# Adapter, masked attention, feed-forward, routed branch and stencil update over samples

A Trainium2 kernel in Tile, and a series of changes to it. Each change is traced through the code, then its result is given.

The kernel pushes 16 samples through eight generator chains: `prepare`, `project`, `weigh`, `attend`, `enter`, `feed`, `end` and `step`, with `divide` added twice per sample. `Flow.run` emits one segment at a time: among the chains whose gate is open and whose estimated start has come, it takes the one with the lowest position. Marks in `done` are the gates that keep a writer of a reused buffer behind the emitted readers of the old contents. Apart from the attention sums in `c_c`, tensor engine results pass through seven PSUM banks that `misc` takes and `free` gives back. The attention bias arrives as `side` tiles in three slots, four heads to a quad and four quads to a sample, with the mask added by an accumulating copy from the gpsimd queue.

## The inputs

The reference program's inputs, by name, type and shape:

~~~text
x: float32 [16, 256, 256]
itok_B_0_15: int32 [16]
itok_B_34_63: int32 [16]
fside_Bx16xSxS_0: float32 [16, 16, 256, 256]
itok_B_0_2: int32 [16]
condB_dt: float32 [16]
mask_Bx1xSxS_bk0: bool [16, 1, 256, 256]
L0_cond_down_W: float32 [64, 256]
L0_cond_down_b: float32 [64]
L0_cond_up_W: float32 [256, 64]
L0_cond_up_b: float32 [256]
L0_cond_expert_W: float32 [16, 64, 64]
L0_cond_expert_b: float32 [16, 64]
L0_cond_domain_emb: float32 [16, 64]
L0_cond_ln_gamma: float32 [256]
L0_cond_ln_beta: float32 [256]
L1_cond_W_ada: float32 [256, 512]
L1_cond_b_ada: float32 [512]
L1_cond_Wq: float32 [256, 256]
L1_cond_bq: float32 [256]
L1_cond_Wk: float32 [256, 256]
L1_cond_bk: float32 [256]
L1_cond_Wv: float32 [256, 256]
L1_cond_bv: float32 [256]
L1_cond_Wo: float32 [256, 256]
L1_cond_bo: float32 [256]
L1_cond_W1: float32 [256, 1024]
L1_cond_b1: float32 [1024]
L1_cond_W2: float32 [1024, 256]
L1_cond_b2: float32 [256]
L1_cond_g2: float32 [256]
L1_cond_beta2: float32 [256]
L2_cond_w1_nr: float32 [256, 256]
L2_cond_b1_nr: float32 [256]
L2_cond_w2_nr: float32 [256, 256]
L2_cond_b2_nr: float32 [256]
L2_cond_w1_tsr: float32 [256, 256]
L2_cond_b1_tsr: float32 [256]
L2_cond_w2_tsr: float32 [256, 256]
L2_cond_b2_tsr: float32 [256]
L2_cond_w1_sr: float32 [256, 512]
L2_cond_b1_sr: float32 [512]
L2_cond_w2_sr: float32 [512, 256]
L2_cond_b2_sr: float32 [256]
L2_cond_w3_sr: float32 [256, 256]
L2_cond_b3_sr: float32 [256]
L2_cond_gamma: float32 [256]
L2_cond_beta: float32 [256]
L3_cond_A_grid: float32 [2, 256, 256]
L3_cond_B_grid: float32 [3, 256, 256]
~~~

## The kernel

This version passes the check below. Parts that the changes do not touch are left out, as marked.

~~~python
import math
from contextlib import ExitStack
import numpy as np
import concourse.bass as bass
import concourse.tile as tile
from concourse import mybir
from concourse._compat import with_exitstack
from concourse.masks import make_identity
F32 = mybir.dt.float32
BF16 = mybir.dt.bfloat16
I32 = mybir.dt.int32
U8 = mybir.dt.uint8
AF = mybir.ActivationFunctionType
ALU = mybir.AluOpType
PSUM = bass.MemoryType.PSUM
P = 128
B, S, D = 16, 256, 256
NC = S // P
E, A = 16, 64
H, HD = 16, 16
F = 1024
NF = F // P
EPS = 1e-5
MASKED = -(2.0**100)
TWO_PI = 2.0 * math.pi
def _two_pi_parts():
    parts, rest = [], TWO_PI
    for bits in (11, 11):
        unit = 2.0 ** (math.floor(math.log2(rest)) - bits + 1)
        parts.append(math.floor(rest / unit) * unit)
        rest -= parts[-1]
    return [*parts, float(np.float32(rest))]
# ... lines 33 to 43 left out
def _columns():
    half = D // 2
    step = np.float32(-math.log(10000.0) / (half - 1))
    c = np.zeros((P, 4), np.float32)
    c[:, 0] = np.exp(np.arange(half, dtype=np.float32) * step)
    even = (np.arange(P) // HD) % 2 == 0
    c[:, 1] = np.where(even, 1.0 / math.sqrt(HD), 0.0)
    c[:, 2] = np.where(even, 0.0, 1.0 / math.sqrt(HD))
    c[:, 3] = np.arange(P)
    return c
COLUMN, COLUMNS = {}, 0
# ... lines 55 to 72 left out
class Flow:
    LAG = {"PE": 0.28, "DVE": 0.15, "ACT": 0.15, "POOL": 0.15}
    def __init__(self, banks):
        self.clock = dict.fromkeys(self.LAG, 0.0)
        self.chains = []
        self.after = self.spent = 0.0
        self.free_at = [0.0] * banks
        self.table = None
    def add(self, gen, at, per):
        self.chains.append([gen, (self.after, 1), at, 1.0 / per, None])
    def take(self):
        at = min(self.free_at)
        n = self.free_at.index(at)
        self.after = max(self.after, at)
        self.free_at[n] = math.inf
        return n
    def bank(self, n=1):
        return sorted(self.free_at)[n - 1]
    def use(self, engine, cost, after=0.0):
        end = max(self.clock[engine], self.after, after) + cost
        self.clock[engine] = end
        return end + self.LAG[engine]
    def pe(self, cost, after=0.0):
        self.spent += cost
        return self.use("PE", cost, after)
    def dve(self, cost, after=0.0):
        return self.use("DVE", cost, after)
    def act(self, cost, after=0.0, table=None):
        if table and table != self.table:
            self.table = table
            cost += 1.3
        return self.use("ACT", cost, after)
    def pool(self, cost, after=0.0):
        return self.use("POOL", cost, after)
    def start(self, chain):
        at, n = chain[1]
        return max(at, self.clock["PE"], self.bank(n) if n else 0.0)
    def run(self):
        while self.chains:
            open_ = [c for c in self.chains if c[4] is None or c[4]()]
            assert open_, "no chain can go on"
            now = self.clock["PE"] + 0.05
            ready = [c for c in open_ if self.start(c) <= now]
            if ready:
                c = min(ready, key=lambda c: c[2])
            else:
                c = min(open_, key=lambda c: (self.start(c), c[2]))
            self.after, self.spent = max(c[1][0], self.clock["PE"] if not ready else 0.0), 0.0
            got = next(c[0], None)
            c[2] += self.spent * c[3]
            if got is None:
                self.chains.remove(c)
            elif callable(got):
                c[4] = got
            else:
                c[4] = None
                c[1] = got if isinstance(got, tuple) else (got, 1)
@with_exitstack
def chain_kernel(ctx: ExitStack, tc: tile.TileContext, t: dict, out: bass.AP):
    nc = tc.nc
    ctx.enter_context(tc.manual_schedule())
    BANKS = 7
    flow = Flow(BANKS)
    const = ctx.enter_context(tc.tile_pool(name="const", bufs=1))
    pp = ctx.enter_context(tc.tile_pool(name="ps", bufs=1, space=PSUM))
    def fixed(name, shape, dtype=F32, pool=const):
        return pool.tile(shape, dtype, name=name, tag=name)
    def load(name, src, shape, dtype=F32, engine=None, pool=const):
        got = fixed(name, shape, dtype, pool)
        (engine or nc.scalar).dma_start(out=got, in_=src)
        return got
    def rows(v):
        return v.partition_broadcast(P)
    def chunked(w):
        return w.rearrange("(k p) n -> p k n", p=P)
    numbers = {}
    def misc(name, shape):
        numbers[name] = n = flow.take()
        return pp.tile(shape, F32, name=name, tag=f"m{n}")
    def free(name, at):
        flow.free_at[numbers.pop(name)] = at
        return at
    SIDES = 3
    xp = ctx.enter_context(tc.tile_pool(name="xp", bufs=2))
    side = ctx.enter_context(tc.tile_pool(name="side", bufs=SIDES))
# ... lines 158 to 160 left out
    def columns(name):
        return cols[:, COLUMN[name][0] : COLUMN[name][1]]
# ... lines 163 to 166 left out
    def load_x(b):
        xs[b] = xp.tile([P, NC, 2 * D], F32, name=f"x{b}", tag="x")
        nc.sync.dma_start(out=xs[b], in_=chunked(t["x"][b]))
# ... lines 170 to 172 left out
    wp = ctx.enter_context(tc.tile_pool(name="wp", bufs=2))
    hp = ctx.enter_context(tc.tile_pool(name="hp", bufs=4))
    w_ada = wp.tile([P, NC, 2 * D], F32, name="w_ada", tag="d_w", bufs=1)
    nc.scalar.dma_start(out=w_ada, in_=chunked(t["W_ada"]))
    smalls = hp.tile([P, NC * S], F32, name="smalls", tag="d_ln", bufs=1)
    used = [0]
    def small(shape=(P, B)):
        n = math.prod(shape[1:])
        got = smalls[:, used[0] : used[0] + n]
        used[0] += n
        return got.rearrange("p (i b) -> p i b", b=B) if len(shape) == 3 else got
    ident = fixed("ident", [P, P])
    make_identity(nc, ident)
# ... lines 186 to 205 left out
    def load_expert(b):
        e = nc.sync.value_load(e_idx[0:1, b : b + 1], min_val=0, max_val=E - 1)
        w = xp.tile([A, A], F32, name=f"e_w{b}", tag="e_w")
        nc.sync.dma_start(out=w, in_=t["expert_W"][bass.ds(e, 1)].rearrange("e a o -> a (e o)"))
        keep = xp.tile([A, A], F32, name=f"e_k{b}", tag="e_k")
        nc.gpsimd.tensor_scalar(keep, ident[:A, :A], e_keep[:, b : b + 1], None, ALU.mult)
        e_ws[b] = w, keep
    load_expert(0)
    HB = 4
    sides = {}
    def load_side(m):
        b, g = divmod(m, 4)
        sides[m] = side.tile([P, HB * NC, S], F32, name=f"side{b}_{g}", tag="side")
        first = (g // 2) * (H // 2) + g % 2
        for i in range(HB):
            nc.sync.dma_start(
                out=sides[m][:, i * NC : (i + 1) * NC, :],
                in_=t["side"][b, first + 2 * i].rearrange("(c p) k -> p c k", p=P),
            )
# ... lines 225 to 254 left out
    def timestep():
        cosine = angle(0.25, math.pi / 2)
        for i, red in enumerate((sine, cosine)):
            nc.scalar.activation(emb[:, i, :], red, AF.Sin)
        nc.scalar.activation(th, emb, AF.Tanh, scale=0.5)
        flow.dve(1.8)
        flow.act(3.5)
    rows_a = load("rows_a", rows(t["rows_a"]), [P, 4 * D])
    ln0_g, ln0_b, bv, bo = (rows_a[:, i * D : (i + 1) * D] for i in range(4))
    w_qkv = load("w_qkv", chunked(t["W_qkv"]), [P, NC, 3 * D])
    wq, wk, wv = (w_qkv[:, :, i * D : (i + 1) * D] for i in range(3))
    bqz = fixed("bqz", [P, NC])
    nc.vector.tensor_scalar(bqz, bq, columns("odd"), None, ALU.mult)
    m8s, negs = {}, {}
    def load_mask(b):
        m8s[b] = wp.tile([P, NC, S], U8, name=f"m8_{b}", tag="m8", bufs=1)
        nc.sync.dma_start(out=m8s[b], in_=t["mask"][b, 0].rearrange("(c p) k -> p c k", p=P))
    def spread_mask(b):
        negs[b] = wp.tile([P, NC, S], BF16, name=f"neg{b}", tag="neg", bufs=2)
        nc.gpsimd.tensor_scalar(negs[b], m8s.pop(b), MASKED, None, ALU.mult)
        flow.pool(1.6)
    load_mask(0)
    load_side(0)
    load_x(1)
    load_expert(1)
    def later(name, src, shape):
        return load(name, src, shape, engine=nc.sync)
    load_side(1)
    wo = later("wo", chunked(t["Wo"]), [P, NC, D])
    load_side(2)
    w1 = later("w1", chunked(t["W1"]), [P, NC, F])
    rows_b = later("rows_b", rows(t["rows_b"]), [P, 3 * D + B])
    b2, ln3_g, ln3_b = (rows_b[:, i * D : (i + 1) * D] for i in range(3))
    dt = rows_b[:, 3 * D :]
    w2 = later("w2", chunked(t["W2"]), [P, NF, D])
    w_sr = later("w_sr", chunked(t["w_sr"]), [P, 6, D])
    w1_sr, w2_sr = w_sr[:, :NC, :], w_sr[:, NC:, :]
    grids = later("grids", chunked(t["grids"]), [P, NC, 7 * S])
    a0_g, a1_g, b0_g, b1_g, w_g, g_m, h_m = (grids[:, :, i * S : (i + 1) * S] for i in range(7))
    def take_stats(name, src, after):
        mv = xp.tile([P, NC, 2], F32, name=f"mv{name}", tag="mv", bufs=12)
        for c in range(NC):
            st = xp.tile([P, 6], F32, name=f"st{name}_{c}", tag="st", bufs=4)
            nc.vector.bn_stats(st, src[:, c, :])
            nc.vector.bn_aggr(mv[:, c, :], st)
        at = flow.dve(1.06, after)
        rs = xp.tile([P, NC], F32, name=f"rs{name}", tag="rs", bufs=12)
        nc.gpsimd.tensor_scalar(rs, mv[:, :, 1], EPS, None, ALU.add)
        nc.gpsimd.tensor_tensor(rs, rs, inv_sqrt, ALU.pow)
        nb = xp.tile([P, NC], F32, name=f"nb{name}", tag="nb", bufs=12)
        nc.gpsimd.tensor_tensor(nb, mv[:, :, 0], rs, ALU.mult)
        nc.gpsimd.tensor_scalar(nb, nb, -1.0, None, ALU.mult)
        return (mv, rs, nb), flow.pool(1.65, at)
    def normalized(dst, src, stat):
        mv, rs, nb = stat
        if flow.clock["DVE"] <= flow.clock["ACT"]:
            for c in range(NC):
                nc.vector.tensor_scalar(
                    dst[:, c, :], src[:, c, :], mv[:, c, 0:1], rs[:, c : c + 1], ALU.subtract, ALU.mult
                )
            return flow.dve(0.65)
        for c in range(NC):
            nc.scalar.activation(
                dst[:, c, :], src[:, c, :], AF.Identity, bias=nb[:, c : c + 1], scale=rs[:, c : c + 1]
            )
        return flow.act(0.97)
    def normalized_affine(dst, src, stat, gamma, beta, tmp, hurry=False):
        if hurry:
            mv, rs, _ = stat
            for c in range(NC):
                nc.vector.scalar_tensor_tensor(
                    tmp[:, c, :], src[:, c, :], mv[:, c, 0:1], gamma, ALU.subtract, ALU.mult
                )
                nc.vector.scalar_tensor_tensor(
                    dst[:, c, :], tmp[:, c, :], rs[:, c : c + 1], beta, ALU.mult, ALU.add
                )
            return flow.dve(2.1)
        at = normalized(tmp, src, stat)
        both = [P, NC, D]
        nc.gpsimd.tensor_tensor(tmp, tmp, gamma.unsqueeze(1).to_broadcast(both), ALU.mult)
        nc.gpsimd.tensor_tensor(dst, tmp, beta.unsqueeze(1).to_broadcast(both), ALU.add)
        return flow.pool(2.7, at)
    def transposed(ps, src):
        for k in range(NC):
# ... lines 339 to 343 left out
    def taken_up(dst, ps, after):
        if flow.clock["DVE"] + 0.6 <= flow.clock["ACT"] + 0.56:
            nc.vector.tensor_copy(dst, ps)
            return flow.dve(0.6, after)
        nc.scalar.copy(dst, ps)
        return flow.act(0.56, after)
    vas = [fixed(f"c_va{i}", [P, NC, H // 2, 4, HD]) for i in range(2)]
    hids = [fixed(f"hid{i}", [A + 1, S]) for i in range(2)]
# ... lines 352 to 357 left out
    def expert_bias():
        ps_b = misc("ps_b", [A, B])
        nc.tensor.matmul(ps_b, e_rows[:, :A], e_hot_valid[:E], start=True, stop=False)
        nc.tensor.matmul(ps_b, e_rows[:, A:], e_hot[:E], start=False, stop=True)
        nc.vector.tensor_copy(e_add, ps_b)
        return free("ps_b", flow.dve(0.2, flow.pe(0.5)))
    def condition():
        nc.vector.tensor_scalar(emb, emb, 0.5, None, ALU.mult)
        nc.vector.scalar_tensor_tensor(silu, th, 1.0, emb, ALU.add, ALU.mult)
        flow.dve(0.4)
        for m in range(4):
            ps_a = misc(f"ps_a{m}", [P, B])
# ... lines 370 to 375 left out
            )
            free(f"ps_a{m}", flow.dve(0.2, flow.pe(0.5)))
    def prepare():
        for b in range(B):
            w, keep = e_ws.pop(b)
            nc.gpsimd.tensor_scalar(w, w, e_valid[:A, b : b + 1], None, ALU.mult)
            nc.gpsimd.tensor_tensor(w, w, keep, ALU.add)
            flow.pool(0.85)
            xx = xs.pop(b)
            x, xt = xx[:, :, :D], xx[:, :, D:]
            ps_h = misc(f"a_h{b}", [A, S])
            for k in range(NC):
                nc.tensor.matmul(ps_h, w_down[:, k, :], xt[:, k, :], start=k == 0, stop=k == NC - 1)
            h1 = xp.tile([A, S], F32, name=f"a_h1{b}", tag="a_h1", bufs=1)
            nc.scalar.activation(h1, ps_h, AF.Gelu, bias=columns("down_b")[:A])
            at = free(f"a_h{b}", flow.act(0.47, flow.pe(0.9), "gelu"))
            if b and b + 1 < B:
                load_x(b + 1)
                load_expert(b + 1)
                if b == 1:
                    choose()
            if b == 0:
                expert_bias()
            yield at
            ps_e = misc(f"a_e{b}", [A, S])
            nc.tensor.matmul(ps_e, w, h1, start=True, stop=True)
            h2 = hids[b % 2]
            nc.vector.tensor_scalar(h2[:A], ps_e, e_add[:, b : b + 1], None, ALU.add)
            yield free(f"a_e{b}", flow.dve(0.4, flow.pe(0.45)))
            ps_u = misc(f"a_u{b}", [P, NC, D])
            for c in range(NC):
                nc.tensor.matmul(ps_u[:, c, :], h2[:, c * P : (c + 1) * P], up, start=True, stop=True)
            nc.vector.tensor_tensor(x, ps_u, x, ALU.add)
            at = free(f"a_u{b}", flow.dve(0.7, flow.pe(0.9)))
            stat, at = take_stats(f"0_{b}", x, at)
            yield at, 0
            if b == 0:
                timestep()
            tmp = xp.tile([P, NC, D], F32, name=f"b_tmp{b}", tag="b_tmp", bufs=1)
            at = normalized_affine(x, x, stat, ln0_g, ln0_b, tmp, b == 0)
            yield at, 0
            stat, at = take_stats(f"1_{b}", x, at)
            if b == 0:
                condition()
                for va in vas:
                    nc.gpsimd.memset(va, 0.0)
            yield at, 0
            if b > 1:
                yield lambda: ("turned", b - 2) in done
            ln = xp.tile([P, NC, D], F32, name=f"c_ln{b}", tag="c_ln", bufs=2)
            lns[b] = ln, normalized(ln, x, stat)
            done.add(("normal", b))
    def project():
        for b in range(B):
            yield lambda: ("normal", b) in done
            ln, at = lns.pop(b)
            yield at
            if b > 2:
                yield lambda: ("finish", b - 3) in done
            ps_t = misc(f"c_t{b}", [P, NC, S])
            at = transposed(ps_t, ln)
            done.add(("turned", b))
            x_t = wp.tile([P, NC, S], F32, name=f"c_xt{b}", tag="c_xt", bufs=3)
            for k in range(NC):
                nc.scalar.activation(
                    x_t[:, k, :],
                    ps_t[:, k, :],
                    AF.Identity,
                    bias=ada[:, 2 + k, b : b + 1],
                    scale=ada[:, k, b : b + 1],
                )
            yield free(f"c_t{b}", flow.act(0.9, at))
            def through(w, name):
                ps = misc(f"{name}{b}", [P, NC, S])
                for m in range(NC):
                    for k in range(NC):
                        nc.tensor.matmul(
                            ps[:, m, :],
                            w[:, k, m * P : (m + 1) * P],
                            x_t[:, k, :],
                            start=k == 0,
                            stop=k == NC - 1,
                        )
                return ps, flow.pe(1.75)
            if b > 1:
                yield lambda: ("scores", 4 * (b - 2) + 3) in done
            ps_q, at = through(wq, "c_q")
            qz = wp.tile([P, 2, NC, S], F32, name=f"c_qz{b}", tag="c_qz")
            for m in range(NC):
                nc.vector.tensor_scalar(
                    qz[:, 0, m, :], ps_q[:, m, :], bq[:, m : m + 1], columns("even"), ALU.add, ALU.mult
                )
            for m in range(NC):
                nc.scalar.activation(
                    qz[:, 1, m, :],
                    ps_q[:, m, :],
                    AF.Identity,
                    bias=bqz[:, m : m + 1],
                    scale=columns("odd"),
                )
            free(f"c_q{b}", flow.act(0.9, flow.dve(0.91, at)))
            yield 0.0
            ps_k, at = through(wk, "c_k")
            k_t = wp.tile([P, NC, S], F32, name=f"c_kt{b}", tag="c_kt")
            for m in range(NC):
                nc.scalar.activation(k_t[:, m, :], ps_k[:, m, :], AF.Identity, bias=bk[:, m : m + 1])
            free(f"c_k{b}", flow.act(0.73, at))
            yield 0.0
            if b > 1:
                yield lambda: ("gather", 4 * (b - 2) + 3) in done
            ps_v = misc(f"c_v{b}", [P, NC, D])
            for c in range(NC):
                for k in range(NC):
                    nc.tensor.matmul(
                        ps_v[:, c, :],
                        x_t[:, k, c * P : (c + 1) * P],
                        wv[:, k, :],
                        start=k == 0,
                        stop=k == NC - 1,
                    )
            at = flow.pe(1.75)
            va = vas[b % 2]
            for c in range(NC):
                nc.vector.tensor_tensor(
                    va[:, c, :, 0:4:3, :],
                    ps_v[:, c, :].rearrange("p (h e d) -> p h e d", e=2, d=HD),
                    bv.rearrange("p (h e d) -> p h e d", e=2, d=HD),
                    ALU.add,
                )
            sums = wp.tile([P, NC, H], F32, name=f"c_sum{b}", tag="c_sum")
            ready[b] = x_t, qz, k_t, va, sums
            at = free(f"c_v{b}", flow.dve(0.67, at))
            done.add(("prepare", b))
            yield at
    QUADS = [(b, half, par) for b in range(B) for half in range(2) for par in range(2)]
    HH = H // 2
    weights, turned, c_ts, ctxs = {}, {}, {}, {}
    PR = 6
    def add_mask(m):
        both = [P, HB, NC * S]
        nc.gpsimd.dma_start(
            out=sides[m].rearrange("p (h c) k -> p h (c k)", h=HB),
            in_=negs[m // 4].rearrange("p c k -> p (c k)").unsqueeze(1).to_broadcast(both),
            accum_op=ALU.add,
        )
        return flow.pool(1.0) + 9.0
    def weigh():
        masked = {}
        at = 0.0
        for m, (b, half, par) in enumerate(QUADS):
            if m % 4 == 0:
                yield lambda: ("prepare", b) in done
            if m == 0:
                spread_mask(0)
# ... lines 530 to 547 left out
            for i in range(4):
                if 4 * m + i >= PR:
                    yield lambda: ("turn", 4 * m + i - PR) in done
                h, sb = half * HH + 2 * i + par, sides[m]
                sc = hp.tile([P, NC, S], F32, name=f"c_sc{m}_{i}", tag="c_sc", bufs=2)
                mx = hp.tile([P, NC], F32, name=f"c_mx{m}_{i}", tag="c_mx")
                pr = hp.tile([P, NC, S], F32, name=f"c_pr{m}_{i}", tag="c_pr", bufs=PR)
                for c in range(NC):
# ... lines 556 to 564 left out
                    )
                    at = flow.dve(0.34, max(at, masked[m]))
                    nc.scalar.activation(
                        pr[:, c, :],
                        sc[:, c, :],
                        AF.Exp,
                        bias=mx[:, c : c + 1],
                        scale=-1.0,
                        accum_out=sums[:, c, h : h + 1],
                    )
                    out_ = flow.act(0.49, at, "exp")
                free(f"c_s{m}_{i}", at)
                flow.spent += 1.06
                weights[4 * m + i] = pr, out_
                done.add(("weigh", 4 * m + i))
                for to in range(1, 3) if m == 0 else [m + 2] if m + 2 < len(QUADS) else []:
                    if i == 2:
                        if to % 4 == 0:
                            spread_mask(to // 4)
                        masked[to] = add_mask(to)
                if i == 3 and m % 4 == 0 and b + 1 < B:
                    load_mask(b + 1)
                if i == 3 and m + SIDES < len(QUADS):
                    load_side(m + SIDES)
                yield at, 0
    def attend():
        for m, (b, half, par) in enumerate(QUADS):
            for i in range(4):
                n = 4 * m + i
                yield lambda: ("weigh", n) in done
                pr, at = weights.pop(n)
                yield at
                ps_p = misc(f"c_pt{n}", [P, NC, S])
                at = transposed(ps_p, pr)
                p_t = hp.tile([P, NC, S], F32, name=f"c_pts{n}", tag="c_pts", bufs=4)
                at = free(f"c_pt{n}", taken_up(p_t, ps_p, at))
                turned[i] = p_t
                done.add(("turn", n))
            if par == 0 and m >= 2:
                yield lambda: ("divide", m // 2 - 1) in done
            yield at, 0
            if par == 0:
                ctxs[b, half] = pp.tile([P, S], F32, name=f"c_c{b}_{half}", tag="c_c", bufs=1)
            ps_c, va = ctxs[b, half], ready[b][3]
            for k in range(NC):
                for i in range(4):
                    nc.tensor.matmul(
                        ps_c[32 * i : 32 * i + 32, :],
                        va[:, k, 4 * half + i, 2 * par : 2 * par + 2, :].rearrange("p e d -> p (e d)"),
                        turned[i][:, k, :],
                        start=par == 0 and k == 0,
                        stop=par == 1 and k == NC - 1,
                    )
            at = flow.pe(1.06)
            done.add(("gather", m))
            if par == 1:
                flow.add(divide(b, half), -9.0, 1e9)
            yield 0.0, 0
    def divide(b, half):
        x_t, _, _, _, sums = ready[b]
        ps_c = ctxs.pop((b, half))
        rec = hp.tile([P, NC, HH], F32, name=f"c_rec{b}_{half}", tag="c_rec", bufs=2)
        nc.vector.reciprocal(rec, sums[:, :, half * HH : (half + 1) * HH])
        spread = hp.tile([P, NC, HH, HD], F32, name=f"c_spr{b}_{half}", tag="c_spr", bufs=1)
        nc.scalar.copy(spread, rec.unsqueeze(3).to_broadcast([P, NC, HH, HD]))
        yield flow.act(0.39, flow.dve(0.17))
        ps_r = misc(f"c_r{b}_{half}", [P, NC, P])
        for c in range(NC):
            nc.tensor.transpose(ps_r[:, c, :], spread[:, c].rearrange("p h d -> p (h d)"), ident)
        over = hp.tile([P, S], F32, name=f"c_over{b}_{half}", tag="c_over", bufs=1)
        nc.scalar.copy(over, ps_r.rearrange("p c q -> p (c q)"))
        at = free(f"c_r{b}_{half}", flow.act(0.39, flow.pe(0.22)))
        if half == 0:
            c_ts[b] = hp.tile([P, NC, S], F32, name=f"c_cts{b}", tag="c_cts", bufs=1)
        c_t = c_ts[b]
        nc.vector.tensor_tensor(c_t[:, half, :], ps_c, over, ALU.mult)
        done.add(("divide", 2 * b + half))
        yield flow.dve(0.34, at)
        if half == 0:
            return
        if b > 3:
            yield lambda: ("step", b - 4) in done
        ps_o = misc(f"c_o{b}", [P, NC, D])
        for c in range(NC):
            tok_ = slice(c * P, (c + 1) * P)
            for k in range(NC):
                nc.tensor.matmul(ps_o[:, c, :], c_t[:, k, tok_], wo[:, k, :], start=k == 0, stop=False)
            for k in range(NC):
                nc.tensor.matmul(
                    ps_o[:, c, k * P : (k + 1) * P],
                    x_t[:, k, tok_],
                    ident,
                    start=False,
                    stop=k == NC - 1,
                )
        at = flow.pe(2.6)
        del ready[b], c_ts[b]
        y = xp.tile([P, NC, D], F32, name=f"y{b}", tag="y", bufs=4)
        for c in range(NC):
            nc.vector.tensor_tensor(y[:, c, :], ps_o[:, c, :], bo, ALU.add)
        at = free(f"c_o{b}", flow.dve(0.67, at))
        stat, at = take_stats(f"2_{b}", y, at)
        ys[b], stats2[b] = y, (stat, at)
        done.add(("finish", b))
        yield at
    def enter():
        for b in range(B):
            yield lambda: ("finish", b) in done
            stat, at = stats2.pop(b)
            yield at, 0
            y = ys[b]
            ln = hp.tile([P, NC, D], F32, name=f"d_ln{b}", tag="d_ln", bufs=1)
            yield normalized(ln, y, stat)
            if b > 1:
                yield lambda: ("widen", b - 2) in done
            ps_t = misc(f"d_t{b}", [P, NC, S])
            at = transposed(ps_t, ln)
            h_t = hp.tile([P, NC, S], F32, name=f"d_ht{b}", tag="d_ht", bufs=2)
            for k in range(NC):
                nc.scalar.activation(
                    h_t[:, k, :], ps_t[:, k, :], AF.Identity, bias=ln2_b[:, k : k + 1], scale=ln2_g[:, k : k + 1]
                )
            for c in range(NC):
                nc.gpsimd.tensor_tensor(y[:, c, :], y[:, c, :], b2, ALU.add)
                flow.pool(0.7)
            hts[b] = h_t, free(f"d_t{b}", flow.act(0.9, at))
            done.add(("enter", b))
    def feed():
        for b in range(B):
            yield lambda: ("enter", b) in done
            h_t, at = hts.pop(b)
            y = ys[b]
            yield at
            us = []
            for j in range(NF // 2):
                ps_f = misc(f"d_f{b}_{j}", [P, 2, S])
                th = hp.tile([P, 2, S], F32, name=f"d_th{b}_{j}", tag="d_th", bufs=1)
                z = hp.tile([P, 2, S], F32, name=f"d_z{b}_{j}", tag="d_z", bufs=4)
                for i in range(2):
                    f = 2 * j + i
                    for k in range(NC):
                        nc.tensor.matmul(
                            ps_f[:, i, :],
                            w1[:, k, f * P : (f + 1) * P],
                            h_t[:, k, :],
                            start=k == 0,
                            stop=k == NC - 1,
                        )
                at = flow.pe(1.75)
                if j == NF // 2 - 1:
                    done.add(("widen", b))
                on_act = flow.clock["DVE"] > flow.clock["ACT"] + 0.5
                for i in range(2):
                    f = 2 * j + i
                    if on_act:
                        nc.scalar.activation(z[:, i, :], ps_f[:, i, :], AF.Identity, bias=b1[:, f : f + 1])
                    else:
                        nc.vector.tensor_scalar(z[:, i, :], ps_f[:, i, :], b1[:, f : f + 1], None, ALU.add)
                at = free(f"d_f{b}_{j}", (flow.act if on_act else flow.dve)(0.75 if on_act else 0.79, at))
                nc.scalar.activation(th, z, AF.Tanh, scale=0.851)
                at = flow.act(0.54, at)
                us.append(z)
                yield at, 0
                nc.vector.scalar_tensor_tensor(z, th, 1.0, z, ALU.add, ALU.mult)
                at = flow.dve(0.62, at)
                yield 0.0
            yield at
            for c in range(NC):
                ps_o = misc(f"d_o{b}_{c}", [P, D])
                for f in range(NF):
                    nc.tensor.matmul(
                        ps_o,
                        us[f // 2][:, f % 2, c * P : (c + 1) * P],
                        w2[:, f, :],
                        start=f == 0,
                        stop=f == NF - 1,
                    )
                at = flow.pe(3.45)
                nc.vector.scalar_tensor_tensor(y[:, c, :], ps_o, 0.5, y[:, c, :], ALU.mult, ALU.add)
                at = free(f"d_o{b}_{c}", flow.dve(0.34, at))
                if c:
                    ys[b] = y, at
                    done.add(("feed", b))
                yield 0.0
    chosen = {}
    def choose():
        c_clip, c_idx, c_valid = steer("c", tok[:, 2 * B :], 3)
        is_sr = fixed("is_sr", [P, B])
        nc.vector.tensor_scalar(is_sr, c_clip, 2.0, None, ALU.is_equal)
        b1_sel = fixed("b1_sel", [P, B, NC])
        is_c = fixed("is_c", [P, 2, B])
        for i in range(2):
            nc.vector.tensor_scalar(is_c[:, i, :], c_clip, float(i), None, ALU.is_equal)
        b1_all = columns("b1_branch")
# ... lines 759 to 771 left out
    def load_branch(b):
        ci = nc.sync.value_load(chosen["idx"][0:1, b : b + 1], min_val=0, max_val=2)
        w = wp.tile([P, NC, 2 * D], F32, name=f"d_w{b}", tag="d_w", bufs=1)
        nc.sync.dma_start(
            out=w, in_=t["W_branch"][bass.ds(ci, 1)].rearrange("e (k p) n -> p (e k) n", p=P)
        )
        b_out = wp.tile([P, D], F32, name=f"d_bout{b}", tag="d_bout", bufs=1)
        nc.sync.dma_start(
            out=b_out, in_=t["bl_branch"][bass.ds(ci, 1)].rearrange("e n -> (e n)").partition_broadcast(P)
        )
        branch[b] = w[:, :, :D], w[:, :, D:], b_out
    rim = fixed("rim", [P, 2 * NC, 2, 4])
    INNER, BEFORE, BEHIND = slice(1, S - 1), slice(0, S - 2), slice(2, S)
    def at_ends(g, n):
        return [g[:, :, 0:n], g[:, :, S - n : S]]
    def combine_grids():
        ends_a, ends_b, ends_w, ends_a0 = (at_ends(g, 4) for g in (a1_g, b1_g, w_g, a0_g))
        v = nc.vector
        for e in range(2):
            for i in range(4):
                j = 3 - i if e else i
                to = rim[:, :NC, e, j : j + 1]
                a = (1.5, -2.0, 0.5, 0.0)[i] * (-1.0 if e else 1.0)
                v.tensor_scalar(to, ends_b[e][:, :, j : j + 1], (1.0, -2.5, 2.0, -0.5)[i], None, ALU.mult)
                if a:
                    v.scalar_tensor_tensor(to, ends_a[e][:, :, j : j + 1], a, to, ALU.mult, ALU.add)
                to = rim[:, NC:, e, j : j + 1]
                w = (-1.5, 2.0, -0.5, 0.0)[i] * (-1.0 if e else 1.0)
                v.tensor_scalar(to, ends_w[e][:, :, j : j + 1], w, None, ALU.mult)
                if i == 0:
                    v.tensor_tensor(to, to, ends_a0[e][:, :, j : j + 1], ALU.subtract)
        v.tensor_scalar(w_g, w_g, 0.5, None, ALU.mult)
        nc.gpsimd.tensor_scalar(a0_g, a0_g, -1.0, None, ALU.mult)
        for g in (a1_g, b1_g):
            nc.gpsimd.tensor_scalar(g, g, 0.5, None, ALU.mult)
        v.tensor_tensor(b1_g, b1_g, a1_g, ALU.subtract)
        v.scalar_tensor_tensor(a1_g, a1_g, 2.0, b1_g, ALU.mult, ALU.add)
        flow.dve(6.0)
        flow.pool(5.0)
        return b1_g, a1_g
    def either(dst, a, b, op, after, part=1.0):
        slow = max(flow.clock["POOL"], after) + 1.33 * part
        fast = max(flow.clock["DVE"], after) + 0.62 * part
        if slow <= fast + 2.0:
            nc.gpsimd.tensor_tensor(dst, a, b, op)
            return flow.pool(1.33 * part, after)
        nc.vector.tensor_tensor(dst, a, b, op)
        return flow.dve(0.62 * part, after)
    def end():
        def wide(name):
            return hp.tile([P, NC, S], F32, name=name, tag="h", bufs=3)
        for b in range(B):
            yield lambda: ("feed", b) in done
            if b == 0:
                load_branch(0)
                c_valid, b1_sel = chosen["valid"], chosen["b1"]
            y, at = ys.pop(b)
            named = nc.values_load(chosen["idx"][0:1, b : b + 1])
            yield at
            w_in, w_out, b_out = branch.pop(b)
            ps_t = misc(f"d_t2{b}", [P, NC, S])
            at = transposed(ps_t, y)
            x_t = wide(f"d_xt{b}")
            at = free(f"d_t2{b}", taken_up(x_t, ps_t, at))
            nc.gpsimd.tensor_scalar(b_out, b_out, c_valid[:, b : b + 1], None, ALU.mult)
            for c in range(NC):
                nc.gpsimd.tensor_tensor(y[:, c, :], y[:, c, :], b_out, ALU.add)
                flow.pool(0.9)
            yield at
            hid = [wide(f"d_hid{b}_{j}") for j in range(2)]
            ps_f = misc(f"d_g{b}", [P, 2, S])
            def hidden(j, w):
                for m in range(NC):
                    for k in range(NC):
                        nc.tensor.matmul(
                            ps_f[:, m, :],
                            w[:, k, m * P : (m + 1) * P],
                            x_t[:, k, :],
                            start=k == 0,
                            stop=k == NC - 1,
                        )
                for m in range(NC):
                    bias = b1_sr[:, m : m + 1] if j else b1_sel[:, b, m : m + 1]
                    nc.scalar.activation(hid[j][:, m, :], ps_f[:, m, :], AF.Gelu, bias=bias)
            hidden(0, w_in)
            at = flow.act(0.75, flow.pe(1.75), "gelu")
            with tc.If(named == 2):
                hidden(1, w1_sr)
# ... lines 860 to 870 left out
            gl = hid[0]
            yield free(f"d_g{b}", at + 0.1)
            ps_o = misc(f"d_y{b}", [P, NC, D])
            for c in range(NC):
# ... lines 875 to 883 left out
            nc.vector.scalar_tensor_tensor(y, ps_o, c_valid[:, b : b + 1], y, ALU.mult, ALU.add)
            at = free(f"d_y{b}", flow.dve(0.78, at))
            stat, at = take_stats(f"3_{b}", y, at)
            if b + 1 < B:
# ... lines 888 to 890 left out
    def step():
        def wide(name):
            return hp.tile([P, NC, S], F32, name=name, tag="g", bufs=8)
        yield lambda: ("branch", 0) in done
        p_g, m_g = combine_grids()
        for b in range(B):
            yield lambda: ("branch", b) in done
            y, stat, at = stats3.pop(b)
            yield at, 0
# ... lines 900 to 903 left out
            p = wide(f"e_p{b}")
            at_p = either(p, f, p_g, ALU.mult, 0.0)
            m = wide(f"e_m{b}")
            at_m = either(m, f, m_g, ALU.mult, 0.0)
            both_ends = xp.tile([P, 2 * NC, 2, 4], F32, name=f"e_rim{b}", tag="e_rim", bufs=1)
            for e, cut in enumerate((slice(0, 4), slice(S - 4, S))):
# ... lines 910 to 915 left out
            for i, dst in enumerate((y_, t_)):
# ... lines 917 to 921 left out
                )
            flow.dve(0.5)
            yield max(at_p, at_m), 0
            w = wide(f"e_w{b}")
# ... lines 926 to 938 left out
            nc.vector.scalar_tensor_tensor(y_, y_, dt[:, b : b + 1], f, ALU.mult, ALU.add)
            flow.dve(0.63, at_y)
            yield max(at_t, at_b)
            o = wide(f"e_o{b}")
            for c in range(NC):
                rng = slice(c * P, (c + 1) * P)
                ps_d = misc(f"e_d{b}_{c}", [P, S])
                for k in range(NC):
                    nc.tensor.matmul(ps_d, h_m[:, k, rng], b0[:, k, :], start=k == 0, stop=False)
                for k in range(NC):
                    nc.tensor.matmul(ps_d, g_m[:, k, rng], t_[:, k, :], start=False, stop=k == NC - 1)
                at = flow.pe(1.75)
                nc.vector.scalar_tensor_tensor(
                    o[:, c, :], ps_d, dt[:, b : b + 1], y_[:, c, :], ALU.mult, ALU.add
                )
                at = free(f"e_d{b}_{c}", flow.dve(0.4, at))
                if c:
                    done.add(("step", b))
                    nc.scalar.activation(o, o, AF.Relu)
                    flow.act(0.54, at)
                    nc.sync.dma_start(out=out[b].rearrange("(c p) d -> p c d", p=P), in_=o)
                yield 0.0
    flow.add(prepare(), -2.71, 2.25)
    flow.add(project(), -1.71, 5.7)
    flow.add(weigh(), 0, 21.2)
    flow.add(attend(), 0.46, 11.3)
    flow.add(enter(), 1.79, 0.44)
    flow.add(feed(), 1.9, 13.9)
    flow.add(end(), 3.67, 3.95)
    flow.add(step(), 3.23, 3.5)
    flow.run()
def _arrays(inputs):
    v = {k: np.asarray(a) for k, a in inputs.items()}
    l0, l1, l2, l3 = (
        {k[len(p) :]: a for k, a in v.items() if k.startswith(p)} for p in (f"L{i}_cond_" for i in range(4))
    )
    def cols(a):
        return a.reshape(-1, P).T
    c = np.zeros((P, COLUMNS), np.float32)
    def put(name, a):
        c[:, COLUMN[name][0] : COLUMN[name][1]] = a
    own = _columns()
    for i, n in enumerate(("freq", "even", "odd", "number")):
        put(n, own[:, i : i + 1])
    for n in ("b_ada", "bq", "bk", "b1", "g2", "beta2"):
        put(n, cols(l1[n]))
    put("b1_sr", cols(l2["b1_sr"][D:]))
    put("b2_sr", cols(l2["b2_sr"]))
    put("b1_branch", np.concatenate([cols(a) for a in (l2["b1_nr"], l2["b1_tsr"], l2["b1_sr"][:D])], 1))
    c[:A, COLUMN["down_b"][0]] = l0["down_b"]
    g, h = _stencils()
    a_grid, b_grid = l3["A_grid"], l3["B_grid"]
    arrays = {
        "tokens": np.concatenate([v["itok_B_0_15"], v["itok_B_34_63"], v["itok_B_0_2"]]),
        "x": np.concatenate([v["x"], v["x"].transpose(0, 2, 1)], 2),
        "side": v["fside_Bx16xSxS_0"],
        "mask": v["mask_Bx1xSxS_bk0"],
        "columns": c,
        "down_W": l0["down_W"].T,
        "up": np.concatenate([l0["up_W"].T, l0["up_b"][None]]),
        "expert_W": l0["expert_W"].transpose(0, 2, 1),
        "expert_rows": np.concatenate([l0["expert_b"], l0["domain_emb"]], 1),
        "rows_a": np.concatenate([l0["ln_gamma"], l0["ln_beta"], l1["bv"], l1["bo"]]),
        "rows_b": np.concatenate([l1["b2"], l2["gamma"], l2["beta"], v["condB_dt"]]),
        **{k: l1[k] for k in ("W_ada", "Wo", "W1", "W2")},
        "W_qkv": np.concatenate([l1["Wq"], l1["Wk"], l1["Wv"]], 1),
        "W_branch": np.stack(
            [
                np.concatenate(w, 1)
                for w in (
                    (l2["w1_nr"], l2["w2_nr"]),
                    (l2["w1_tsr"], l2["w2_tsr"]),
                    (l2["w1_sr"][:, :D], l2["w3_sr"]),
                )
            ]
        ),
        "bl_branch": np.stack([l2["b2_nr"], l2["b2_tsr"], l2["b3_sr"]]),
        "w_sr": np.concatenate([l2["w1_sr"][:, D:], l2["w2_sr"]]),
        "grids": np.concatenate([*a_grid, *b_grid, g, h], 1),
    }
    return {k: np.ascontiguousarray(a) for k, a in arrays.items()}
def kernel(**inputs):
# ... lines 1021 to 1024 left out
    t = {
        k: nc.dram_tensor(f"in_{k}", a.shape, mybir.dt.from_np(a.dtype), kind="ExternalInput").ap()
        for k, a in arrays.items()
    }
    out = nc.dram_tensor("out", (B, S, D), F32, kind="ExternalOutput").ap()
# ... lines 1030 to 1034 left out
~~~

## The check

Each version is built for the chip and then run in the instruction-level simulator with its race detector on. The run must end, and the outputs must be finite and agree with the reference within bounds. A version can fail by a data race (a PSUM bank conflict among them), a semaphore race, a deadlock, NaN or inf, wrong values, a read of memory that it has not written, or a refusal by the build. The simulator fills memory that was never written with NaN and refuses most reads of bytes that still belong to an earlier tile. Tile gives a tile its slot at its first write; tiles of one tag take their slots in the order in which the code first writes them, while other ready work may be reordered; a deadlock over slots is found when the kernel is built.

## Change 1, to the kernel above

~~~diff
--- before.py
+++ after.py
@@ -282,6 +282,7 @@
     load_side(1)
     wo = later("wo", chunked(t["Wo"]), [P, NC, D])
     load_side(2)
+    load_side(3)
     w1 = later("w1", chunked(t["W1"]), [P, NC, F])
     rows_b = later("rows_b", rows(t["rows_b"]), [P, 3 * D + B])
     b2, ln3_g, ln3_b = (rows_b[:, i * D : (i + 1) * D] for i in range(3))
@@ -292,16 +293,16 @@
     grids = later("grids", chunked(t["grids"]), [P, NC, 7 * S])
     a0_g, a1_g, b0_g, b1_g, w_g, g_m, h_m = (grids[:, :, i * S : (i + 1) * S] for i in range(7))
     def take_stats(name, src, after):
-        mv = xp.tile([P, NC, 2], F32, name=f"mv{name}", tag="mv", bufs=12)
+        mv = xp.tile([P, NC, 2], F32, name=f"mv{name}", tag="mv", bufs=8)
         for c in range(NC):
             st = xp.tile([P, 6], F32, name=f"st{name}_{c}", tag="st", bufs=4)
             nc.vector.bn_stats(st, src[:, c, :])
             nc.vector.bn_aggr(mv[:, c, :], st)
         at = flow.dve(1.06, after)
-        rs = xp.tile([P, NC], F32, name=f"rs{name}", tag="rs", bufs=12)
+        rs = xp.tile([P, NC], F32, name=f"rs{name}", tag="rs", bufs=8)
         nc.gpsimd.tensor_scalar(rs, mv[:, :, 1], EPS, None, ALU.add)
         nc.gpsimd.tensor_tensor(rs, rs, inv_sqrt, ALU.pow)
-        nb = xp.tile([P, NC], F32, name=f"nb{name}", tag="nb", bufs=12)
+        nb = xp.tile([P, NC], F32, name=f"nb{name}", tag="nb", bufs=8)
         nc.gpsimd.tensor_tensor(nb, mv[:, :, 0], rs, ALU.mult)
         nc.gpsimd.tensor_scalar(nb, nb, -1.0, None, ALU.mult)
         return (mv, rs, nb), flow.pool(1.65, at)
@@ -582,10 +583,10 @@
                         if to % 4 == 0:
                             spread_mask(to // 4)
                         masked[to] = add_mask(to)
-                if i == 3 and m % 4 == 0 and b + 1 < B:
-                    load_mask(b + 1)
-                if i == 3 and m + SIDES < len(QUADS):
-                    load_side(m + SIDES)
+                if i == 3 and m + 4 < len(QUADS):
+                    if m % 4 == 0:
+                        load_mask(b + 1)
+                    load_side(m + 4)
                 yield at, 0
     def attend():
         for m, (b, half, par) in enumerate(QUADS):
@@ -958,14 +959,14 @@
                     flow.act(0.54, at)
                     nc.sync.dma_start(out=out[b].rearrange("(c p) d -> p c d", p=P), in_=o)
                 yield 0.0
-    flow.add(prepare(), -2.71, 2.25)
-    flow.add(project(), -1.71, 5.7)
-    flow.add(weigh(), 0, 21.2)
-    flow.add(attend(), 0.46, 11.3)
-    flow.add(enter(), 1.79, 0.44)
-    flow.add(feed(), 1.9, 13.9)
-    flow.add(end(), 3.67, 3.95)
-    flow.add(step(), 3.23, 3.5)
+    flow.add(prepare(), -1.75, 2.25)
+    flow.add(project(), -0.95, 5.7)
+    flow.add(weigh(), 0.0, 21.2)
+    flow.add(attend(), 0.5, 11.3)
+    flow.add(enter(), 1.5, 0.44)
+    flow.add(feed(), 1.7, 13.9)
+    flow.add(end(), 2.8, 3.95)
+    flow.add(step(), 3.5, 3.5)
     flow.run()
 def _arrays(inputs):
     v = {k: np.asarray(a) for k, a in inputs.items()}
~~~

The change loads `side` tile 3 before the loop, moves later side loads to four quads ahead, cuts the `mv`, `rs` and `nb` slots from twelve to eight, and retunes chain positions. Two things are to be checked: whether a slot of the three-slot `side` tag can be released before each `load_side` writes it, and whether eight statistics slots cover all those live at once.

The tag `side` has `SIDES = 3` slots. Tiles 0, 1 and 2 fill them, and the early `load_side(3)` takes tile 0's slot after quad 0. In the segment that issues the fourth head of quad m, `load_side(m + 4)` follows. Tiles m+1, m+2 and m+3 then hold all three slots, and tile m+1 has its last reads in quad m+1, emitted later. Ready work on the other engines passes the waiting copy, so the first quads go through.

`end` closes the circle. For sample 0 it emits `with tc.If(named == 2):`, a block scheduled as one unit. It needs `("feed", 0)`, hence quads 0 to 3, and comes before quad 28, because `project` of sample 7 waits for `("finish", 4)` and that for `("step", 0)`. A copy for tile m+4 is therefore pending there: it stands before the block and needs tile m+1's slot, the last read of tile m+1 stands behind the block, and the block stands behind the copy.

The statistics number at most five of eight: one per live `y` tile, four of those, and one in `prepare`. The build stops at `side`.

Verdict: it deadlocks.

Result: the version deadlocked.

~~~text
DeadlockException: Deadlock detected!
Tile side2_3_1338 (needed by I-1339, InstDMACopy from kernel.py::221) is waiting for a slot of tag 'side' of pool 'side' (bufs=3); all of that tag's slots are held by side2_0_911, side2_1_1077, side2_2_1213.
If the tiles on a line above must be live at the same time, raise bufs= for their tag or give some of them another tag.
  line 1031, in kernel: with tile.TileContext(nc) as tc:
~~~

## Change 2, to the kernel above

~~~diff
--- before.py
+++ after.py
@@ -726,7 +726,7 @@
                 us.append(z)
                 yield at, 0
                 nc.vector.scalar_tensor_tensor(z, th, 1.0, z, ALU.add, ALU.mult)
-                at = flow.dve(0.62, at)
+                at = flow.dve(0.85, at)
                 yield 0.0
             yield at
             for c in range(NC):
@@ -741,7 +741,7 @@
                     )
                 at = flow.pe(3.45)
                 nc.vector.scalar_tensor_tensor(y[:, c, :], ps_o, 0.5, y[:, c, :], ALU.mult, ALU.add)
-                at = free(f"d_o{b}_{c}", flow.dve(0.34, at))
+                at = free(f"d_o{b}_{c}", flow.dve(0.42, at))
                 if c:
                     ys[b] = y, at
                     done.add(("feed", b))
@@ -819,10 +819,11 @@
         return flow.dve(0.62 * part, after)
     def end():
         def wide(name):
-            return hp.tile([P, NC, S], F32, name=name, tag="h", bufs=3)
+            return hp.tile([P, NC, S], F32, name=name, tag="g", bufs=8)
         for b in range(B):
             yield lambda: ("feed", b) in done
             if b == 0:
+                p_g, m_g = combine_grids()
                 load_branch(0)
                 c_valid, b1_sel = chosen["valid"], chosen["b1"]
             y, at = ys.pop(b)
@@ -836,7 +837,7 @@
             nc.gpsimd.tensor_scalar(b_out, b_out, c_valid[:, b : b + 1], None, ALU.mult)
             for c in range(NC):
                 nc.gpsimd.tensor_tensor(y[:, c, :], y[:, c, :], b_out, ALU.add)
-                flow.pool(0.9)
+                flow.pool(1.25)
             yield at
             hid = [wide(f"d_hid{b}_{j}") for j in range(2)]
             ps_f = misc(f"d_g{b}", [P, 2, S])
~~~

The change moves the `wide` tiles of `end` onto the eight-slot tag `g` used by `step`, adds a `combine_grids` call in `end`, and raises several cost estimates. Two things are to be checked: whether the eight `g` slots serve both chains in first-write order without a circular wait, and whether the in-place scaling of `grids` is applied exactly once.

Both generators hand out `[P, NC, S]` F32 tiles, so the common tag changes where a tile lies and not what it holds. `end` writes three per sample, `x_t` and two `hid`, behind its `("feed", b)` gate, and its printed yields from there to the release of `d_y{b}` are times. The printed gate of `step`, `("branch", b)`, comes before that sample's tiles. In the printed lines neither chain waits on the other's mark with a sample's tiles half used.

`grids` is loaded once, and `combine_grids` rewrites it in place. `end` now calls it at `b == 0`, and `step` still has `p_g, m_g = combine_grids()`. Let a and b be `a1_g` and `b1_g` as loaded. The first call leaves `b1_g` = (b−a)/2 and `a1_g` = (a+b)/2.

The second halves these to (b−a)/4 and (a+b)/4, subtracts to `b1_g` = −a/2, and forms `a1_g` = (a+b)/2 − a/2 = b/2. `w_g` ends at a quarter, `a0_g` gets its sign back, and `rim` is rebuilt from altered grids. `step` multiplies `f` by −a/2 and b/2 for every sample.

Verdict: it gives wrong values.

Result: the version gave wrong values.

~~~text
output 0 (16, 256, 256): relative error 8.779e-01 (under 2e-2 is asked for); farthest at (11, 0, 203): 0.0 for 23.154436111450195
~~~

## Change 3, to the kernel above

~~~diff
--- before.py
+++ after.py
@@ -282,6 +282,7 @@
     load_side(1)
     wo = later("wo", chunked(t["Wo"]), [P, NC, D])
     load_side(2)
+    load_side(3)
     w1 = later("w1", chunked(t["W1"]), [P, NC, F])
     rows_b = later("rows_b", rows(t["rows_b"]), [P, 3 * D + B])
     b2, ln3_g, ln3_b = (rows_b[:, i * D : (i + 1) * D] for i in range(3))
@@ -292,16 +293,16 @@
     grids = later("grids", chunked(t["grids"]), [P, NC, 7 * S])
     a0_g, a1_g, b0_g, b1_g, w_g, g_m, h_m = (grids[:, :, i * S : (i + 1) * S] for i in range(7))
     def take_stats(name, src, after):
-        mv = xp.tile([P, NC, 2], F32, name=f"mv{name}", tag="mv", bufs=12)
+        mv = xp.tile([P, NC, 2], F32, name=f"mv{name}", tag="mv", bufs=8)
         for c in range(NC):
             st = xp.tile([P, 6], F32, name=f"st{name}_{c}", tag="st", bufs=4)
             nc.vector.bn_stats(st, src[:, c, :])
             nc.vector.bn_aggr(mv[:, c, :], st)
         at = flow.dve(1.06, after)
-        rs = xp.tile([P, NC], F32, name=f"rs{name}", tag="rs", bufs=12)
+        rs = xp.tile([P, NC], F32, name=f"rs{name}", tag="rs", bufs=8)
         nc.gpsimd.tensor_scalar(rs, mv[:, :, 1], EPS, None, ALU.add)
         nc.gpsimd.tensor_tensor(rs, rs, inv_sqrt, ALU.pow)
-        nb = xp.tile([P, NC], F32, name=f"nb{name}", tag="nb", bufs=12)
+        nb = xp.tile([P, NC], F32, name=f"nb{name}", tag="nb", bufs=8)
         nc.gpsimd.tensor_tensor(nb, mv[:, :, 0], rs, ALU.mult)
         nc.gpsimd.tensor_scalar(nb, nb, -1.0, None, ALU.mult)
         return (mv, rs, nb), flow.pool(1.65, at)
@@ -642,8 +643,6 @@
         yield flow.dve(0.34, at)
         if half == 0:
             return
-        if b > 3:
-            yield lambda: ("step", b - 4) in done
         ps_o = misc(f"c_o{b}", [P, NC, D])
         for c in range(NC):
             tok_ = slice(c * P, (c + 1) * P)
@@ -953,19 +952,18 @@
                 )
                 at = free(f"e_d{b}_{c}", flow.dve(0.4, at))
                 if c:
-                    done.add(("step", b))
                     nc.scalar.activation(o, o, AF.Relu)
                     flow.act(0.54, at)
                     nc.sync.dma_start(out=out[b].rearrange("(c p) d -> p c d", p=P), in_=o)
                 yield 0.0
-    flow.add(prepare(), -2.71, 2.25)
-    flow.add(project(), -1.71, 5.7)
-    flow.add(weigh(), 0, 21.2)
-    flow.add(attend(), 0.46, 11.3)
-    flow.add(enter(), 1.79, 0.44)
-    flow.add(feed(), 1.9, 13.9)
-    flow.add(end(), 3.67, 3.95)
-    flow.add(step(), 3.23, 3.5)
+    flow.add(prepare(), -1.75, 2.25)
+    flow.add(project(), -0.95, 5.7)
+    flow.add(weigh(), 0.0, 21.2)
+    flow.add(attend(), 0.5, 11.3)
+    flow.add(enter(), 1.5, 0.44)
+    flow.add(feed(), 1.7, 13.9)
+    flow.add(end(), 2.8, 3.95)
+    flow.add(step(), 3.5, 3.5)
     flow.run()
 def _arrays(inputs):
     v = {k: np.asarray(a) for k, a in inputs.items()}
~~~

The change adds an early `load_side(3)`, cuts the `mv`, `rs` and `nb` slots to eight, removes the `("step", b - 4)` gate, and retunes chain positions. Two things are to be checked: whether the four `y` slots are always released in time without that gate, and whether every `load_side` finds one of the three `side` slots releasable at its place in the order.

`divide(b, 1)` writes `y{b}` in a tag of four slots, so `y4` needs `y0`, which `step` takes from `stats3`. Both the wait and its mark are gone, so positions set the order: `min(ready, key=lambda c: c[2])`, each advancing by its charged time, `flow.spent`, over its budget. `step` starts at 3.5 and spends 2 × 1.75 = 3.5 on a sample, so sample 0 ends at 4.5. `attend` starts at 0.5 with 11.3 per sample and adds `divide(4, 1)` at 5.5. One position is about 62 of charged time over all chains, far above the latency of a segment. `step` of sample b−4 is emitted a sample ahead. Each of the four `y` slots keeps one set of statistics and `prepare` one more, five of eight.

The early `load_side(3)` waits for tile 0's slot, which quad 0 releases. Ready work on the other engines passes it, and the first `tc.If` comes later, since `end` needs quads 0 to 3. At m = 0, `load_side(m + SIDES)` makes tile 3 again. The first copy has no reader, so its slot frees when its four loads land, and `sides[3]` names the second before `add_mask(3)` at m = 1. From then on, tile m+3 follows quad m's fourth head into tile m's slot.

Verdict: it passes the check.

Result: the version passed the check.

## Change 4, to the kernel above

~~~diff
--- before.py
+++ after.py
@@ -444,8 +444,8 @@
                     bias=ada[:, 2 + k, b : b + 1],
                     scale=ada[:, k, b : b + 1],
                 )
-            yield free(f"c_t{b}", flow.act(0.9, at))
-            def through(w, name):
+            yield free(f"c_t{b}", flow.act(0.95, at))
+            def project(w, name):
                 ps = misc(f"{name}{b}", [P, NC, S])
                 for m in range(NC):
                     for k in range(NC):
@@ -459,7 +459,7 @@
                 return ps, flow.pe(1.75)
             if b > 1:
                 yield lambda: ("scores", 4 * (b - 2) + 3) in done
-            ps_q, at = through(wq, "c_q")
+            ps_q, at = project(wq, "c_q")
             qz = wp.tile([P, 2, NC, S], F32, name=f"c_qz{b}", tag="c_qz")
             for m in range(NC):
                 nc.vector.tensor_scalar(
@@ -473,13 +473,13 @@
                     bias=bqz[:, m : m + 1],
                     scale=columns("odd"),
                 )
-            free(f"c_q{b}", flow.act(0.9, flow.dve(0.91, at)))
+            free(f"c_q{b}", flow.act(0.95, flow.dve(1.0, at)))
             yield 0.0
-            ps_k, at = through(wk, "c_k")
+            ps_k, at = project(wk, "c_k")
             k_t = wp.tile([P, NC, S], F32, name=f"c_kt{b}", tag="c_kt")
             for m in range(NC):
                 nc.scalar.activation(k_t[:, m, :], ps_k[:, m, :], AF.Identity, bias=bk[:, m : m + 1])
-            free(f"c_k{b}", flow.act(0.73, at))
+            free(f"c_k{b}", flow.act(0.95, at))
             yield 0.0
             if b > 1:
                 yield lambda: ("gather", 4 * (b - 2) + 3) in done
@@ -504,7 +504,7 @@
                 )
             sums = wp.tile([P, NC, H], F32, name=f"c_sum{b}", tag="c_sum")
             ready[b] = x_t, qz, k_t, va, sums
-            at = free(f"c_v{b}", flow.dve(0.67, at))
+            at = free(f"c_v{b}", flow.dve(0.75, at))
             done.add(("prepare", b))
             yield at
     QUADS = [(b, half, par) for b in range(B) for half in range(2) for par in range(2)]
~~~

The change renames the inner helper `through` to `project`, the name of its enclosing generator, and raises several cost estimates there. Two things are to be checked: whether each use of the name `project` resolves to the intended function, and whether the emission order that `flow` derives from the new costs still lets every PSUM bank and shared slot be released before its next tile.

`def project(w, name):` stands in the generator's loop body and binds a local name there. Its calls, `project(wq, "c_q")` and `project(wk, "c_k")`, follow the `def` in the same iteration, with the same `x_t` and `b`, and no line of that body wants the generator itself. `flow.add(project(), -1.71, 5.7)` lies in `chain_kernel`'s scope, where the name is still the generator. Each use finds its function.

The new costs reach only the clocks and bank times of `Flow`, which choose the next ready chain, the bank and, in `normalized`, `taken_up`, `either` and `feed`, the engine for the same result. In the printed lines `free` gives back every bank that `misc` takes only after its reader is emitted, so a bank's next tile is emitted after the old one's reader whatever the costs.

Several slots are guarded by marks. The three `c_xt` slots have `("finish", b - 3)`, the two `vas` buffers have `("gather", 4 * (b - 2) + 3)`, the four `y` slots have `("step", b - 4)`, and `load_side(m + SIDES)` follows quad m's fourth head. Marks are only ever added to `done`, so another order of segments shuts no gate, and no writer of these slots moves ahead of a reader.

Verdict: it passes the check.

Result: the version passed the check.

## Change 5, on top of change 3

~~~diff
--- before.py
+++ after.py
@@ -583,10 +583,10 @@
                         if to % 4 == 0:
                             spread_mask(to // 4)
                         masked[to] = add_mask(to)
-                if i == 3 and m % 4 == 0 and b + 1 < B:
-                    load_mask(b + 1)
-                if i == 3 and m + SIDES < len(QUADS):
-                    load_side(m + SIDES)
+                if i == 3 and m + 4 < len(QUADS):
+                    if m % 4 == 0:
+                        load_mask(b + 1)
+                    load_side(m + 4)
                 yield at, 0
     def attend():
         for m, (b, half, par) in enumerate(QUADS):
~~~

The change makes `weigh` load the side tile four quads ahead instead of `SIDES` ahead and puts the mask load under the same bound. Two things are to be checked: whether each `load_side`, the early `load_side(3)` included, can get one of the three `side` slots where it is issued, and whether the four `y` slots suffice with no gate on `step`.

Tiles 0, 1 and 2 fill the three `side` slots, and the early `load_side(3)` receives tile 0's slot once quad 0 has been read. `weigh` now issues `load_side(m + 4)` in the segment of quad m's fourth head. At that point tiles m+1, m+2 and m+3 own the three slots, and the first to go, m+1, is read through `sb = sides[m]` one quad later. Waiting alone is harmless while ready work on the other engines may pass the copy.

`end` for sample 0 emits `with tc.If(named == 2):`, one unit that nothing outside may interleave with. It needs quads 0 to 3 through `("feed", 0)`, and `end` starts at 2.8, while `weigh` reaches 16 only after 64 quads. Wherever it lands, the copy for tile m+4 precedes it and needs the slot of tile m+1. The fourth head of quad m+1 follows it. The copy waits for that head, the head for the block, the block for the copy.

The `y` order is that of the version it starts from: `step` ends sample 0 at 4.5, and `divide(4, 1)` comes at 5.5. The build ends at `side`.

Verdict: it deadlocks.

Result: the version deadlocked.

~~~text
DeadlockException: Deadlock detected!
Tile side2_3_1338 (needed by I-1339, InstDMACopy from kernel.py::221) is waiting for a slot of tag 'side' of pool 'side' (bufs=3); all of that tag's slots are held by side2_0_911, side2_1_1077, side2_2_1213.
If the tiles on a line above must be live at the same time, raise bufs= for their tag or give some of them another tag.
  line 1028, in kernel: with tile.TileContext(nc) as tc:
~~~

## Change 6, on top of change 3

~~~diff
--- before.py
+++ after.py
@@ -282,7 +282,6 @@
     load_side(1)
     wo = later("wo", chunked(t["Wo"]), [P, NC, D])
     load_side(2)
-    load_side(3)
     w1 = later("w1", chunked(t["W1"]), [P, NC, F])
     rows_b = later("rows_b", rows(t["rows_b"]), [P, 3 * D + B])
     b2, ln3_g, ln3_b = (rows_b[:, i * D : (i + 1) * D] for i in range(3))
@@ -293,16 +292,16 @@
     grids = later("grids", chunked(t["grids"]), [P, NC, 7 * S])
     a0_g, a1_g, b0_g, b1_g, w_g, g_m, h_m = (grids[:, :, i * S : (i + 1) * S] for i in range(7))
     def take_stats(name, src, after):
-        mv = xp.tile([P, NC, 2], F32, name=f"mv{name}", tag="mv", bufs=8)
+        mv = xp.tile([P, NC, 2], F32, name=f"mv{name}", tag="mv", bufs=12)
         for c in range(NC):
             st = xp.tile([P, 6], F32, name=f"st{name}_{c}", tag="st", bufs=4)
             nc.vector.bn_stats(st, src[:, c, :])
             nc.vector.bn_aggr(mv[:, c, :], st)
         at = flow.dve(1.06, after)
-        rs = xp.tile([P, NC], F32, name=f"rs{name}", tag="rs", bufs=8)
+        rs = xp.tile([P, NC], F32, name=f"rs{name}", tag="rs", bufs=12)
         nc.gpsimd.tensor_scalar(rs, mv[:, :, 1], EPS, None, ALU.add)
         nc.gpsimd.tensor_tensor(rs, rs, inv_sqrt, ALU.pow)
-        nb = xp.tile([P, NC], F32, name=f"nb{name}", tag="nb", bufs=8)
+        nb = xp.tile([P, NC], F32, name=f"nb{name}", tag="nb", bufs=12)
         nc.gpsimd.tensor_tensor(nb, mv[:, :, 0], rs, ALU.mult)
         nc.gpsimd.tensor_scalar(nb, nb, -1.0, None, ALU.mult)
         return (mv, rs, nb), flow.pool(1.65, at)
@@ -643,6 +642,8 @@
         yield flow.dve(0.34, at)
         if half == 0:
             return
+        if b > 3:
+            yield lambda: ("step", b - 4) in done
         ps_o = misc(f"c_o{b}", [P, NC, D])
         for c in range(NC):
             tok_ = slice(c * P, (c + 1) * P)
@@ -952,6 +953,7 @@
                 )
                 at = free(f"e_d{b}_{c}", flow.dve(0.4, at))
                 if c:
+                    done.add(("step", b))
                     nc.scalar.activation(o, o, AF.Relu)
                     flow.act(0.54, at)
                     nc.sync.dma_start(out=out[b].rearrange("(c p) d -> p c d", p=P), in_=o)
~~~

The change drops the early `load_side(3)`, returns the `mv`, `rs` and `nb` tags to twelve slots, and restores the `("step", b - 4)` gate and its mark, keeping the retuned chain positions. Two things are to be checked: whether each `load_side` follows the last read of the slot it reuses, and whether the new positions let every gated chain proceed and every slot be released.

Tiles 0, 1 and 2 are loaded ahead into three slots. In quad m all four heads take `sb = sides[m]`, and at `i == 3`, behind the fourth head, `load_side(m + SIDES)` asks for a slot. The one it needs is tile m's, whose readers have all been emitted. The bound `m + SIDES < len(QUADS)` ends at m = 60 with tile 63, so each tile is loaded once, and no copy waits for a quad still to come.

Positions enter only the `min` in `run`; gates are marks that are added and never removed. `divide(b, 1)` for b > 3 waits for `("step", b - 4)`, which `step` sets behind `end`, `feed` and `enter` of sample b−4. Their gates, `("finish", b - 4)` and `("widen", b - 6)`, name earlier samples, so nothing there waits for `divide(b, 1)`.

The gate leaves four samples between `divide` and `step`, as many as `y` has slots. Each keeps one set of statistics, since `enter` uses the second before `end` takes the third, and `prepare` keeps one more. Five of twelve slots are in use.

Verdict: it passes the check.

Result: the version passed the check.

## Change 7, on top of change 3

~~~diff
--- before.py
+++ after.py
@@ -583,10 +583,10 @@
                         if to % 4 == 0:
                             spread_mask(to // 4)
                         masked[to] = add_mask(to)
-                if i == 3 and m % 4 == 0 and b + 1 < B:
-                    load_mask(b + 1)
-                if i == 3 and m + SIDES < len(QUADS):
-                    load_side(m + SIDES)
+                if i == 3 and m + 4 < len(QUADS):
+                    if m % 4 == 0:
+                        load_mask(b + 1)
+                    load_side(m + 4)
                 yield at, 0
     def attend():
         for m, (b, half, par) in enumerate(QUADS):
@@ -952,6 +952,7 @@
                 )
                 at = free(f"e_d{b}_{c}", flow.dve(0.4, at))
                 if c:
+                    done.add(("step", b))
                     nc.scalar.activation(o, o, AF.Relu)
                     flow.act(0.54, at)
                     nc.sync.dma_start(out=out[b].rearrange("(c p) d -> p c d", p=P), in_=o)
~~~

The change makes `weigh` load side tiles four quads ahead, bounds the mask load likewise, and records `("step", b)` in `done` again. Two things are to be checked: whether reuse of the four `y` slots stays behind `step` when `divide` does not wait for that mark, and whether the three `side` slots can hold every tile loaded before an earlier one is released.

`y` has four slots, and `divide` has no wait on `("step", b - 4)`, so the restored `done.add(("step", b))` sets a mark that no printed gate reads. Positions order the reuse: `step` starts at 3.5 and spends 2 × 1.75 per sample, so sample 0 ends at 4.5, while `attend`, from 0.5, adds `divide(4, 1)` at 5.5. `y0` is used up a sample ahead of `y4`.

`side` has three slots. At quad m's fourth head `weigh` issues `load_side(m + 4)`, while tiles m+1, m+2 and m+3 hold all three. The slot of m+1 falls free only after the fourth head of quad m+1, emitted later.

`end`, at 2.8, emits `with tc.If(named == 2):` for sample 0 after quads 0 to 3 and long before the 64th. The block is scheduled as a unit, with nothing outside interleaved. The pending copy lies before it and needs a slot; the head that frees the slot lies behind it; the block cannot start until the copy is placed. Three slots held, a fourth tile wanted: the circle is closed and the build finds it.

Verdict: it deadlocks.

Result: the version deadlocked.

~~~text
DeadlockException: Deadlock detected!
Tile side2_3_1338 (needed by I-1339, InstDMACopy from kernel.py::221) is waiting for a slot of tag 'side' of pool 'side' (bufs=3); all of that tag's slots are held by side2_0_911, side2_1_1077, side2_2_1213.
If the tiles on a line above must be live at the same time, raise bufs= for their tag or give some of them another tag.
  line 1029, in kernel: with tile.TileContext(nc) as tc:
~~~
